# A change to a kernel

A Trainium2 kernel in raw Bass. Each change is traced through the code before it is run; then its result is given, and at the end why.

## The inputs

From the reference program:

~~~python
kernel_name = 'mk_conv_preact_d1_conv_nchw64_r2_b7154a'
_drawn_inputs = setup_inputs
def setup_inputs(seed: int=0):
    np.random.seed(seed)
    _w = jnp.asarray
    def _rec_inputs():
        import jax
        import jax.numpy as jnp
        _gk = jax.random.key(seed)
        x = -7.109e-05 + 0.9999 * jax.random.normal(jax.random.fold_in(_gk, 1), (16, 32, 128, 128), jnp.float32)
        return x
    x = _rec_inputs()
    def _L0_conv_setup():
        import jax, jax.numpy as jnp
        from jax import lax
        import numpy as np
        B, C, H, W = (16, 32, 128, 128)
        K = 3
        PAD = (K - 1) // 2
        key = jax.random.key(seed)
        ks = jax.random.split(key, 5)
        x = jax.random.normal(ks[0], (B, C, H, W), dtype=jnp.float32)
        w1 = jax.random.normal(ks[1], (C * K * K, C), dtype=jnp.float32) * 0.1
        b1 = jax.random.normal(ks[2], (C * K * K,), dtype=jnp.float32) * 0.1
        fscale = jax.random.normal(ks[3], (C,), dtype=jnp.float32) * 0.1
        conv_bias = jax.random.normal(ks[4], (C,), dtype=jnp.float32) * 0.1
        return {'x': x, 'w1': w1, 'b1': b1, 'fscale': fscale, 'conv_bias': conv_bias}
    _L0_conv_all = _L0_conv_setup()
    _L0_conv_in = {k: v for k, v in _L0_conv_all.items() if k in ('w1', 'b1', 'fscale', 'conv_bias')}
    del _L0_conv_all
    return {'x': x, 'L0_conv_w1': _L0_conv_in['w1'], 'L0_conv_b1': _L0_conv_in['b1'], 'L0_conv_fscale': _L0_conv_in['fscale'], 'L0_conv_conv_bias': _L0_conv_in['conv_bias']}
def setup_inputs(seed=0):
    import zlib
    import numpy as np
    out = dict(_drawn_inputs(seed))
    spreads = {}
    factors = {}
    for name, (base, spread) in spreads.items():
        noise = np.random.default_rng([zlib.crc32(name.encode()), seed]).standard_normal(out[name].shape)
        drawn = base * np.exp(spread * noise) if base else spread * noise
        out[name] = jnp.asarray(drawn.astype(out[name].dtype))
    for name, factor in factors.items():
        out[name] = (out[name] * factor).astype(out[name].dtype)
    return out
~~~

## The kernel

This version passes the check below. Parts that the changes do not touch are left out, as marked.

~~~python
from contextlib import ExitStack
import numpy as np
import concourse.bass as bass
from concourse import mybir
F32 = mybir.dt.float32
ALU = mybir.AluOpType
ACT = mybir.ActivationFunctionType
AX_X = mybir.AxisListType.X
B, C, H, W = 16, 32, 128, 128
TAPS = 3
PARITIES, ROWS, SLOTS = 2, 16, 4
HALF = ROWS * SLOTS
PARTS = PARITIES * HALF
GROUPS = C // SLOTS
STEP = ROWS - 2
BLOCKS = (H - 2) // STEP
COLS = W // PARITIES
STRIDE = COLS + 2
SPAN = BLOCKS * COLS
PAIRED = 7
HALVED = BLOCKS - PAIRED
BANK = 512
BANKS = 2
START = BANK - PAIRED * COLS
END = BANK + HALVED * COLS
LAID = BLOCKS * STRIDE
CONV_TILES = 3
WARM = 240
START_AHEAD, AHEAD = 4, 6
PIECES = ((0, 1), (1, BLOCKS))
IMAGE = H * W
EPS = 1e-5
TINY = 1e-18
SETS = TAPS * TAPS
MATRICES = GROUPS * TAPS
TRIPLES = HALF // TAPS
XBUFS, OBUFS = 5, 2
LOADS = 2
STORES = 2
FIRST_LOADS = 4
PAIR = 2
PAIRS = GROUPS // PAIR
INPUTS = TAPS * C + TAPS
_AT = {}
_N = 0
for _name, _width in (("average", PARTS), ("band", TAPS * HALF), ("turn", TAPS),
                      ("spread", INPUTS), ("phase", PARTS), ("counts", 1)):
    _AT[_name] = (_N, _N + _width)
    _N += _width
CONST_COLS = _N
def place():
    p = np.arange(PARTS)
    return p // HALF, p % HALF // SLOTS, p % SLOTS
def phases():
    _, row, slot = place()
    return (row + slot) % TAPS
def constants():
    parity, row, slot = place()
    phase = phases()
    own = slot[:, None] == np.arange(SLOTS)[None, :]
    same = slot[:, None] == slot[None, :]
    c = np.zeros((PARTS, CONST_COLS), np.float32)
    def put(name, value):
        a, b = _AT[name]
        c[:value.shape[0], a:b] = value.reshape(value.shape[0], -1)
    new = np.where(row < ROWS - STEP, COLS, SPAN).astype(np.float32) / np.float32(IMAGE)
    put("average", same * new[:, None])
    put("counts", (row >= ROWS - STEP).astype(np.float32))
    m = np.arange(HALF)
    near = ((slot[:, None] == m % SLOTS) & (np.abs(row[:, None] - m // SLOTS) <= 1)).astype(np.float32)
    band = np.stack([near, near, near], axis=1)
    band[:, 1] -= 2 * ((slot[:, None] == m % SLOTS) & (row[:, None] == m // SLOTS))
    put("band", band)
    giver_of = np.full(PARTS, TAPS)
    giver_of[:TAPS * C] = np.arange(TAPS * C) // C
    giver_of[TAPS * C:INPUTS] = np.arange(TAPS)
    put("turn", 1.0 - 2.0 * (giver_of[:, None] == np.arange(TAPS)))
    spread = np.zeros((PARTS, INPUTS), np.float32)
    for ph in range(TAPS):
        giver = (parity == 0) & (row == ph)
        spread[:, ph * C:(ph + 1) * C] = np.repeat(own & giver[:, None], GROUPS, axis=1)
        spread[:, TAPS * C + ph] = giver & (slot == 0)
    put("spread", spread)
    put("phase", row[:, None] == phase[None, :])
    return c
def lay_out_weights(w1, b1, fscale, conv_bias):
    _, _, slot = place()
    w = w1.reshape(SLOTS, GROUPS, TAPS, TAPS, SLOTS, GROUPS)
    b = b1.reshape(SLOTS, GROUPS, TAPS, TAPS)
    wr = np.zeros((TAPS, SLOTS, GROUPS, SLOTS, GROUPS, TAPS, TAPS), np.float32)
    br = np.zeros((TAPS, SLOTS, GROUPS, TAPS, TAPS), np.float32)
    for ph in range(TAPS):
        for q in range(TAPS):
# ... lines 94 to 101 left out
def lay_out_image(x):
    v = x.reshape(B, SLOTS, GROUPS, H, COLS, PARITIES)
    w = x.reshape(B, SLOTS, GROUPS, H, W)
    laid = np.zeros((B, PARITIES, ROWS, SLOTS, GROUPS, BLOCKS, STRIDE), np.float32)
    for k in range(PAIRED):
        rows = v[:, :, :, STEP * k:STEP * k + ROWS]
        laid[:, :, :, :, :, k, 1:1 + COLS] = rows.transpose(0, 5, 3, 1, 2, 4)
    for k in range(PAIRED, BLOCKS):
        rows = w[:, :, :, STEP * k:STEP * k + ROWS].transpose(0, 3, 1, 2, 4)
        laid[:, 0, :, :, :, k, 1:2 + COLS] = rows[..., :COLS + 1]
        laid[:, 1, :, :, :, k, 1:2 + COLS] = rows[..., :COLS - 2:-1]
    return laid.reshape(B, PARTS, GROUPS * LAID)
# ... lines 114 to 120 left out
        rows = slice(STEP * k + first, STEP * k + last)
# ... lines 122 to 127 left out
def build(nc, x, w1r, gate, const, out):
    with ExitStack() as ctx:
        def sb(name, shape, dt=F32):
            return ctx.enter_context(nc.sbuf_tensor(name, shape, dt))
        def ps(name, shape):
            return ctx.enter_context(nc.psum_tensor(name, shape, F32))
        def sem(name):
            return ctx.enter_context(nc.semaphore(name))
# ... lines 136 to 148 left out
        warm = sb("warm", [PARTS, 1])
        def const_of(name):
            a, b = _AT[name]
            return cst[:, a:b]
        xs = sb("xs", [PARTS, XBUFS, GROUPS, BLOCKS, STRIDE])
        taps = sb("taps", [PARTS, 2, MATRICES * HALF])
        outs = sb("outs", [PARTS, OBUFS, GROUPS, SPAN])
        linear = sb("linear", [PARTS, GROUPS, SPAN])
        pieces = sb("pieces", [PARTS, 2, GROUPS, len(PIECES), 6])
        row_stats = sb("row_stats", [PARTS, 2, GROUPS, 2])
        shift = sb("shift", [PARTS, 2, 2, GROUPS])
        moments = sb("moments", [PARTS, 2, GROUPS])
        square = sb("square", [PARTS, GROUPS])
        dev_mean = sb("dev_mean", [PARTS, GROUPS])
        factors = sb("factors", [PARTS, 2, GROUPS])
        numbers = sb("numbers", [PARTS, 2, 4, GROUPS])
        VAR, G1, GP, CB = range(4)
        inv_std = sb("inv_std", [PARTS, 2, GROUPS])
        roots = sb("roots", [PARTS, 2, GROUPS])
        beta = sb("beta", [PARTS, 2, GROUPS])
        slope = sb("slope", [PARTS, 2, 2, GROUPS])
        neg_f = factors[:, 0]
        def neg_mean_of(j):
            return shift[:, j % 2, 1]
        avg = sb("avg", [PARTS, GROUPS])
        avg_cols = sb("avg_cols", [PARTS, INPUTS])
        avg_rows = sb("avg_rows", [PARTS, SLOTS * (PARTS + 1)])
        sig = sb("sig", [PARTS, GROUPS * SETS])
        tap = sb("tap", [PARTS, GROUPS, SETS])
        conv_ps = ps("conv_ps", [128, CONV_TILES, BANKS * BANK])
        stat_ps = ps("stat_ps", [128, 512])
        dyn_ps = ps("dyn_ps", [128, 512])
        band_ps = dyn_ps[:, 128:128 + TAPS * HALF]
        mean_ps = stat_ps[:, 0:GROUPS]
        zstats_ps = stat_ps[:, GROUPS:3 * GROUPS]
        avg_ps = stat_ps[0:INPUTS, 128:128 + PARTS]
        sums_ps = dyn_ps[:, 0:GROUPS * SETS]
        first_loaded = [sem(f"first_loaded{k}") for k in range(FIRST_LOADS)]
        x_loaded = [[sem(f"x_loaded{b}_{h}") for h in range(LOADS)] for b in range(XBUFS)]
        outs_free = [sem(f"outs_free{b}") for b in range(OBUFS)]
        gates_loaded = sem("gates_loaded")
        weights_loaded = sem("weights_loaded")
        consts_loaded = sem("consts_loaded")
        ones_set = sem("ones_set")
        table_loaded = sem("table_loaded")
        sides_ready = sem("sides_ready")
        usable_ready = sem("usable_ready")
        parts_ready = sem("parts_ready")
        neg_f_ready = sem("neg_f_ready")
        inv_ready = sem("inv_ready")
        last_columns_set = sem("last_columns_set")
        pieces_done = sem("pieces_done")
        counted_ready = sem("counted_ready")
        rows_done = sem("rows_done")
        mean_half = sem("mean_half")
        mean_done = sem("mean_done")
        neg_mean_ready = sem("neg_mean_ready")
        dev_ready = sem("dev_ready")
        square_ready = sem("square_ready")
        moments_ready = sem("moments_ready")
        zstats_half = sem("zstats_half")
        zstats_done = sem("zstats_done")
        zstats_copied = sem("zstats_copied")
        r_ready = sem("r_ready")
        g1_ready = sem("g1_ready")
        roots_ready = sem("roots_ready")
        beta_ready = sem("beta_ready")
        factors_ready = sem("factors_ready")
# ... lines 217 to 240 left out
        block = ctx.enter_context(nc.Block())
        def at_least(eng, s, value):
            if value > 0:
                eng.wait_ge(s, value)
        def matrix_steps(images):
            return 0 if images == 0 else 1 + PAIRS + 2 * (images - 1)
        def wait_for_x(eng, i, g):
            if i == 0:
                per = GROUPS // FIRST_LOADS
                eng.wait_ge(first_loaded[g // per], 16)
            else:
                eng.wait_ge(x_loaded[i % XBUFS][g // (GROUPS // LOADS)], 16 * (i // XBUFS + (i % XBUFS > 0)))
        @block.sync
        def _(sp):
            def load(i):
                per = GROUPS // LOADS
                for h in range(LOADS):
                    if i >= XBUFS:
                        sp.wait_ge(product_ready, GROUPS * (i - XBUFS) + per * (h + 1))
                        sp.wait_ge(linear_ready, GROUPS * (i - XBUFS) + per * (h + 1))
                    sp.dma_start(xs[:, i % XBUFS, per * h:per * (h + 1)].rearrange("p g k w -> p (g k w)"),
                                 x[i][:, per * h * LAID:per * (h + 1) * LAID]).then_inc(x_loaded[i % XBUFS][h], 16)
            def load_first():
                per = GROUPS // FIRST_LOADS
                for k in range(FIRST_LOADS):
                    sp.dma_start(xs[:, 0, per * k:per * (k + 1)].rearrange("p g k w -> p (g k w)"),
                                 x[0][:, per * k * LAID:per * (k + 1) * LAID]).then_inc(first_loaded[k], 16)
            def store(i, first, count):
                sp.dma_start(out[i][:, first * SPAN:(first + count) * SPAN],
                             outs[:, i % OBUFS, first:first + count].rearrange("p g n -> p (g n)")
                             ).then_inc(outs_free[i % OBUFS], 16)
            load_first()
            sp.dma_start(gates[:].rearrange("p a g -> p (a g)"), gate).then_inc(gates_loaded, 16)
            sp.dma_start(cst[:], const).then_inc(consts_loaded, 16)
            sp.dma_start(w1s[:].rearrange("p s t -> p (s t)"), w1r).then_inc(weights_loaded, 16)
            for i in range(1, XBUFS):
                load(i)
            for i in range(B - 1):
                per = PAIRS // STORES
                for h in range(STORES):
                    sp.wait_ge(out_ready, PAIRS * i + per * (h + 1))
                    store(i, h * per * PAIR, per * PAIR)
                if i + XBUFS < B:
                    load(i + XBUFS)
            for k in range(PAIRS - 1):
                sp.wait_ge(out_ready, PAIRS * (B - 1) + k + 1)
                store(B - 1, k * PAIR, PAIR)
            for k in range(PAIR):
                sp.wait_ge(last_ready, k + 1)
                store(B - 1, (PAIRS - 1) * PAIR + k, 1)
            sp.wait_ge(outs_free[0], 16 * STORES * (B // 2))
            sp.wait_ge(outs_free[1], 16 * STORES * (B // 2 - 1) + 16 * (PAIRS - 1 + PAIR))
        @block.tensor
        def _(pe):
            pe.wait_ge(consts_loaded, 16)
            TOP, BOTTOM = slice(0, HALF), slice(HALF, PARTS)
            def average(rows, cols):
                return const_of("average")[rows, cols]
            def mean_even(j):
                pe.wait_ge(rows_done, j + 1)
                for cols in (TOP, BOTTOM):
                    nc.tensor.matmul(stat_ps[cols, 0:GROUPS], average(TOP, cols), row_stats[TOP, j % 2, :, 0],
                                     start=True, stop=False).then_inc(mean_half, 1)
            def mean_odd(j):
                pe.wait_ge(mean_half, 2 * (j - 1))
                for cols in (TOP, BOTTOM):
                    nc.tensor.matmul(stat_ps[cols, 0:GROUPS], average(BOTTOM, cols), row_stats[BOTTOM, j % 2, :, 0],
                                     start=False, stop=True).then_inc(mean_done, 1)
            def spread_even(j):
                pe.wait_ge(moments_ready, j + 1)
                for cols in (TOP, BOTTOM):
                    nc.tensor.matmul(stat_ps[cols, GROUPS:3 * GROUPS], average(TOP, cols),
                                     moments[TOP].rearrange("p a g -> p (a g)"),
                                     start=True, stop=False).then_inc(zstats_half, 1)
            def spread_odd(j):
                pe.wait_ge(zstats_half, 2 * j)
                for cols in (TOP, BOTTOM):
                    nc.tensor.matmul(stat_ps[cols, GROUPS:3 * GROUPS], average(BOTTOM, cols),
                                     moments[BOTTOM].rearrange("p a g -> p (a g)"),
                                     start=False, stop=True).then_inc(zstats_done, 1)
            def mean_whole(j):
                pe.wait_ge(rows_done, j + 1)
                nc.tensor.matmul(mean_ps, const_of("average"), row_stats[:, j % 2, :, 0],
                                 start=True, stop=True).then_inc(mean_done, 1)
            def spread_whole(j):
                pe.wait_ge(moments_ready, j + 1)
                nc.tensor.matmul(zstats_ps, const_of("average"), moments[:].rearrange("p a g -> p (a g)"),
                                 start=True, stop=True).then_inc(zstats_done, 1)
            def rows_of(rows, s, cols):
                return avg_rows[rows, s * PARTS + cols.start:s * PARTS + cols.stop]
            def averages_whole(j):
                pe.wait_ge(avg_cols_ready, j + 1)
                nc.tensor.matmul(avg_ps, avg_cols[TOP], const_of("phase")[TOP],
                                 start=True, stop=True).then_inc(avg_rows_done, 1)
            def dynamics_whole(j):
                pe.wait_ge(constants_set, 1)
                pe.wait_ge(weights_turned, TAPS)
                pe.wait_ge(avg_rows_ready, j + 1)
                for s in range(SLOTS):
                    ins = nc.tensor.matmul(sums_ps, rows_of(slice(0, INPUTS), s, slice(0, PARTS)), w1s[0:INPUTS, s],
                                           start=s == 0, stop=s == SLOTS - 1)
                ins.then_inc(dyn_done, 1)
            def averages(j):
                pe.wait_ge(avg_cols_ready, j + 1)
                for outs_of in (slice(0, HALF), slice(HALF, INPUTS)):
                    nc.tensor.matmul(stat_ps[outs_of, 128:128 + PARTS], avg_cols[TOP, outs_of], const_of("phase")[TOP],
                                     start=True, stop=True).then_inc(avg_rows_done, 1)
            def dynamics_first(j):
                at_least(pe, matrices_ready, matrix_steps(j))
                pe.wait_ge(avg_rows_ready, j + 1)
                for s in range(SLOTS):
                    for cols in (TOP, BOTTOM):
                        nc.tensor.matmul(sums_ps[cols], rows_of(TOP, s, cols), w1s[TOP, s],
                                         start=s == 0, stop=False).then_inc(dyn_half, 1)
            def dynamics_second(j):
                rest = slice(HALF, INPUTS)
                pe.wait_ge(dyn_half, 2 * SLOTS * j)
                for s in range(SLOTS):
                    for cols in (TOP, BOTTOM):
                        nc.tensor.matmul(sums_ps[cols], rows_of(rest, s, cols), w1s[rest, s],
                                         start=False, stop=s == SLOTS - 1).then_inc(dyn_done, 1)
            def tile(i, g, half):
                return conv_ps[half, (GROUPS * i + g) % CONV_TILES]
            def paired(i, g, given, taken, k, shift, start, stop):
                at = (TAPS * g + k) * HALF
                return nc.tensor.matmul(tile(i, g, taken)[:, START:BANK], taps[given, i % 2, at:at + HALF],
                                        xs[given, i % XBUFS, g, 0:PAIRED, 1 + shift:1 + shift + COLS],
                                        start=start, stop=stop)
            def halved(i, g, half, k, shift, start, stop):
                at = (TAPS * g + k) * HALF
                return nc.tensor.matmul(tile(i, g, half)[:, BANK:END], taps[half, i % 2, at:at + HALF],
                                        xs[half, i % XBUFS, g, PAIRED:BLOCKS, 1 + shift:1 + shift + COLS],
                                        start=start, stop=stop)
            def across_first(i, g):
                paired(i, g, TOP, BOTTOM, 2, 0, True, False)
                paired(i, g, BOTTOM, TOP, 0, 0, True, False)
            def across_second(i, g):
                paired(i, g, TOP, BOTTOM, 0, 1, False, False).then_inc(to_odd_done, 1)
                paired(i, g, BOTTOM, TOP, 2, -1, False, False).then_inc(to_even_done, 1)
            def own_halves(i, g):
                halved(i, g, TOP, 1, 0, True, False)
                halved(i, g, BOTTOM, 1, 0, True, False)
                halved(i, g, TOP, 2, -1, False, False)
                halved(i, g, BOTTOM, 0, -1, False, False)
                halved(i, g, TOP, 0, 1, False, True)
                halved(i, g, BOTTOM, 2, 1, False, True)
            def own_parity(i, g):
                n = GROUPS * i + g
                pe.wait_ge(to_even_done, n + 1)
                paired(i, g, TOP, TOP, 1, 0, False, True).then_inc(even_done, 1)
                pe.wait_ge(to_odd_done, n + 1)
                paired(i, g, BOTTOM, BOTTOM, 1, 0, False, True).then_inc(odd_done, 1)
            def chain(i, at):
                j = i + 1
# ... lines 395 to 418 left out
            def keep_warm(count):
                for _ in range(count):
                    nc.tensor.matmul(conv_ps[:, CONV_TILES - 1, BANK:BANK + WARM], const_of("average")[0:HALF],
                                     cst[0:HALF, 0:WARM], start=True, stop=True)
            mean_whole(0)
            spread_whole(0)
            keep_warm(3)
            pe.wait_ge(last_columns_set, 1)
            averages_whole(0)
            dynamics_whole(0)
# ... lines 429 to 432 left out
            for n, (i, g) in enumerate(tiles):
                chain(i, 2 * g)
                if i == 0 and g % PAIR == 0:
                    pe.wait_ge(matrices_ready, 1 + g // PAIR + 1)
                if i > 0 and g == 0:
                    pe.wait_ge(matrices_ready, matrix_steps(i + 1))
                pe.wait_ge(centred_ready, n + 1)
                at_least(pe, product_ready, n - CONV_TILES + 1)
                across_first(i, g)
                if n > 0:
# ... lines 443 to 446 left out
            own_parity(*tiles[-1])
        @block.vector
        def _(dve):
            def bn(j, g):
                wait_for_x(dve, j, g)
                for k, (a, b) in enumerate(PIECES):
                    ins = nc.vector.bn_stats(pieces[:, j % 2, g, k, :], xs[:, j % XBUFS, g, a:b, 1:1 + COLS])
                ins.then_inc(pieces_done, 1)
            def rows(j):
                dve.wait_ge(pieces_done, GROUPS * (j + 1))
                dve.wait_ge(counted_ready, j + 1)
                for g in range(GROUPS):
                    ins = nc.vector.bn_aggr(row_stats[:, j % 2, g, :], pieces[:, j % 2, g].rearrange("p h s -> p (h s)"))
                ins.then_inc(rows_done, 1)
            def kept_of(j):
                return taps[:, j % 2].rearrange("p (g k m) -> p g k m", k=TAPS, m=HALF)
            bands = band_ps.rearrange("p (k m) -> p k m", m=HALF)
            def whole_triples(j, first, last):
                shape = [PARTS, last - first, TAPS, TRIPLES, TAPS]
                values = tap[:, first:last].rearrange("p g (k q) -> p g k q", q=TAPS)
                nc.vector.tensor_tensor(
                    kept_of(j)[:, first:last, :, 0:TRIPLES * TAPS].rearrange("p g k (a q) -> p g k a q", q=TAPS),
                    bands[:, :, 0:TRIPLES * TAPS].rearrange("p k (a q) -> p k a q", q=TAPS).unsqueeze(1).to_broadcast(shape),
                    values.unsqueeze(3).to_broadcast(shape), ALU.mult).then_inc(matrices_ready, 1)
            def last_column(j):
                values = tap[:].rearrange("p g (k q) -> p g k q", q=TAPS)
                nc.vector.tensor_tensor(
                    kept_of(j)[:, :, :, HALF - 1],
                    bands[:, :, HALF - 1].unsqueeze(1).to_broadcast([PARTS, GROUPS, TAPS]),
                    values[:, :, :, (HALF - 1) % TAPS], ALU.mult).then_inc(matrices_ready, 1)
            def matrices(j):
                dve.wait_ge(tap_ready, j + 1)
                at_least(dve, even_done, GROUPS * (j - 1))
                at_least(dve, odd_done, GROUPS * (j - 1))
                whole_triples(j, 0, GROUPS)
                last_column(j)
            def first_matrices():
                dve.wait_ge(tap_ready, 1)
                last_column(0)
                for k in range(PAIRS):
                    whole_triples(0, PAIR * k, PAIR * (k + 1))
            def product(i, g):
                n = GROUPS * i + g
                if g == 0:
                    dve.wait_ge(beta_ready, i + 1)
                    at_least(dve, outs_free[i % OBUFS], 16 * STORES * (i // OBUFS))
                dve.wait_ge(even_done, n + 1)
                dve.wait_ge(odd_done, n + 1)
                nc.vector.scalar_tensor_tensor(
                    out=outs[:, i % OBUFS, g].rearrange("p (k w) -> p k w", w=COLS),
                    in0=xs[:, i % XBUFS, g, :, 1:1 + COLS], scalar=beta[:, i % 2, g:g + 1],
                    in1=conv_ps[:, n % CONV_TILES, START:END].rearrange("p (k w) -> p k w", w=COLS),
                    op0=ALU.add, op1=ALU.mult).then_inc(product_ready, 1)
            def add_last(g):
                dve.wait_ge(product_ready, GROUPS * (B - 1) + g + 1)
                dve.wait_ge(linear_ready, GROUPS * (B - 1) + g + 1)
                tile = outs[:, (B - 1) % OBUFS, g]
                nc.vector.tensor_tensor(tile, tile, linear[:, g], ALU.add).then_inc(last_ready, 1)
            for g in range(GROUPS):
                bn(0, g)
            dve.wait_ge(consts_loaded, 16)
            nc.vector.tensor_copy(band_ps, const_of("band")).then_inc(constants_set, 1)
            rows(0)
            nc.vector.tensor_copy(avg_cols[:, TAPS * C:], const_of("spread")[:, TAPS * C:]).then_inc(last_columns_set, 1)
            dve.wait_ge(neg_f_ready, 1)
            nc.vector.reciprocal(inv_neg_f[:], neg_f).then_inc(inv_ready, 1)
            for g in range(GROUPS):
                bn(1, g)
# ... lines 515 to 518 left out
            def bn_ahead(j, first, last):
                if j < B:
                    for g in range(first, last):
                        bn(j, g)
            for i in range(B):
# ... lines 524 to 542 left out
                else:
# ... lines 544 to 547 left out
                    bn_ahead(i + 3, 0, 1)
                    if stats:
                        rows(i + 2)
                    product(i, 2)
                    bn_ahead(i + 3, 1, 2)
                    product(i, 3)
                    bn_ahead(i + 3, 2, 3)
                    product(i, 4)
                    if nxt and i > 1:
                        matrices(i + 1)
                    bn_ahead(i + 3, 3, 4)
# ... lines 559 to 561 left out
                        matrices(2)
                    product(i, 6)
                    bn_ahead(i + 3, 5, AHEAD)
                    if i == B - 1:
                        add_last(GROUPS - 2)
                    product(i, 7)
            add_last(GROUPS - 1)
        @block.scalar
        def _(act):
            act.wait_ge(ones_set, 1)
            nc.scalar.activation(warm[:], ones[:, 0:1], ACT.Sigmoid).then_inc(table_loaded, 1)
            act.wait_ge(table_loaded, 1)
            def negative_mean(j):
                act.wait_ge(mean_done, j + 1 if j < 2 else 2 * j)
                nc.scalar.activation(neg_mean_of(j), mean_ps, ACT.Identity, scale=-1.0).then_inc(neg_mean_ready, 1)
            def fill_margins(j):
                act.wait_ge(neg_mean_ready, j + 1)
                for g in range(0, GROUPS, GROUPS // (FIRST_LOADS if j == 0 else LOADS)):
                    wait_for_x(act, j, g)
                between = xs[:, j % XBUFS].rearrange("p g k w -> p g (k w)")[:, :, STRIDE - 1:STRIDE * PAIRED + STRIDE - 1]
                between = between.rearrange("p g (k w) -> p g k w", w=STRIDE)[:, :, :, 0:2]
                nc.scalar.activation(between, neg_mean_of(j).unsqueeze(2).unsqueeze(3).to_broadcast(
                    [PARTS, GROUPS, PAIRED, 2]), ACT.Identity, scale=-1.0).then_inc(margins_ready, 1)
                nc.scalar.activation(xs[:, j % XBUFS, :, 0:BLOCKS:BLOCKS - 1, 0], neg_mean_of(j).unsqueeze(2).to_broadcast(
                    [PARTS, GROUPS, 2]), ACT.Identity, scale=-1.0).then_inc(margins_ready, 1)
            def centre(j, g):
                act.wait_ge(margins_ready, 2 * (j + 1))
                wait_for_x(act, j, g)
                whole = xs[:, j % XBUFS, g].rearrange("p k w -> p (k w)")
                nc.scalar.activation(whole, whole, ACT.Identity, bias=shift[:, j % 2, 1, g:g + 1]).then_inc(centred_ready, 1)
            def copy_stats(j):
                act.wait_ge(zstats_done, 2 * j + 1)
                nc.scalar.activation(numbers[:, j % 2, VAR], zstats_ps[:, GROUPS:], ACT.Identity,
                                     bias=eps[:, 0:1]).then_inc(zstats_copied, 1)
                nc.scalar.activation(dev_mean[:], zstats_ps[:, 0:GROUPS], ACT.Identity).then_inc(zstats_copied, 1)
            def copy_averages(j):
                act.wait_ge(avg_rows_done, 2 * j + 1)
                if j == 0:
                    act.wait_ge(rows_cleared, 1)
                nc.scalar.activation(avg_rows[0:INPUTS].rearrange("p (s w) -> p s w", w=PARTS + 1)[:, :, 0:PARTS:SLOTS],
                                     avg_ps.rearrange("p (m s) -> p s m", s=SLOTS),
                                     ACT.Identity).then_inc(avg_rows_ready, 1)
            def sigmoid(j):
                act.wait_ge(dyn_done, 2 * SLOTS * j + 1)
                at_least(act, tap_ready, j)
                nc.scalar.activation(sig[:], sums_ps, ACT.Sigmoid).then_inc(sig_ready, 1)
            def turn_weights():
                act.wait_ge(consts_loaded, 16)
                act.wait_ge(weights_loaded, 16)
                turned = w1s[:].rearrange("p s (g k q) -> p (s g) k q", k=TAPS, q=TAPS)
                for q in range(TAPS):
                    nc.scalar.activation(turned[:, :, 1, q], turned[:, :, 1, q], ACT.Identity,
                                         scale=const_of("turn")[:, q:q + 1]).then_inc(weights_turned, 1)
            def linear_part(i, g):
                n = GROUPS * i + g
                if g == 0:
                    act.wait_ge(gain_ready, i + 1)
                if g % PAIR == 0:
                    at_least(act, out_ready, PAIRS * (i - 1) + g // PAIR + 1)
                act.wait_ge(centred_ready, n + 1)
                nc.scalar.activation(linear[:, g], xs[:, i % XBUFS, g, :, 1:1 + COLS], ACT.Identity,
                                     bias=slope[:, i % 2, 1, g:g + 1], scale=slope[:, i % 2, 0, g:g + 1]).then_inc(linear_ready, 1)
            def count(j):
                act.wait_ge(consts_loaded, 16)
                act.wait_ge(pieces_done, GROUPS * (j + 1))
                nc.scalar.activation(pieces[:, j % 2, :, 1], pieces[:, j % 2, :, 1], ACT.Identity,
                                     scale=const_of("counts")).then_inc(counted_ready, 1)
            turn_weights()
            count(0)
# ... lines 631 to 645 left out
            for i in range(B):
                nxt, stats = i + 1 < B, i + 2 < B
                for g in range(GROUPS):
                    if nxt and g == (4 if i < 2 else 3):
                        copy_averages(i + 1)
                    if stats and g == (5 if i == 0 else 4):
                        count(i + 2)
                    if nxt and i > 1 and g == 5:
                        sigmoid(i + 1)
                    if stats and i > 0 and g == 6:
                        negative_mean(i + 2)
                        fill_margins(i + 2)
                    if i < 2 and g == 6:
                        sigmoid(i + 1)
                    if i == 0 and g == 7:
                        negative_mean(2)
                        fill_margins(2)
                    linear_part(i, g)
                    if nxt:
                        centre(i + 1, g)
                    if i == 0 and g == 1:
                        copy_stats(1)
                    if i == 1 and g == 0:
                        copy_stats(2)
                    if stats and i > 0 and g == 7:
                        copy_stats(i + 2)
        @block.gpsimd
        def _(pool):
            nc.gpsimd.memset(ones[:], 1.0).then_inc(ones_set, 1)
            nc.gpsimd.memset(minus_half[:], -0.5).then_inc(ones_set, 1)
            nc.gpsimd.memset(eps[:], EPS).then_inc(ones_set, 1)
            nc.gpsimd.memset(shift[:, :, 0], -1.0).then_inc(ones_set, 1)
            nc.gpsimd.memset(avg_rows[:], 0.0).then_inc(rows_cleared, 1)
            pool.wait_ge(gates_loaded, 16)
            nc.gpsimd.tensor_scalar(neg_fs[:], gates[:, 0], -1.0, None, ALU.mult).then_inc(sides_ready, 1)
            nc.gpsimd.tensor_scalar(above[:], gates[:, 0], TINY, None, ALU.is_ge).then_inc(sides_ready, 1)
            nc.gpsimd.tensor_scalar(below[:], gates[:, 0], -TINY, None, ALU.is_le).then_inc(sides_ready, 1)
            pool.wait_ge(sides_ready, 3)
            nc.gpsimd.tensor_tensor(usable[:], above[:], below[:], ALU.add).then_inc(usable_ready, 1)
            pool.wait_ge(usable_ready, 1)
            nc.gpsimd.tensor_tensor(neg_fs[:], neg_fs[:], usable[:], ALU.mult).then_inc(parts_ready, 1)
            nc.gpsimd.tensor_scalar(stand_in[:], usable[:], TINY, -TINY, ALU.mult, ALU.add).then_inc(parts_ready, 1)
            pool.wait_ge(parts_ready, 2)
            nc.gpsimd.tensor_tensor(neg_f, neg_fs[:], stand_in[:], ALU.add).then_inc(neg_f_ready, 1)
            pool.wait_ge(ones_set, 4)
            pool.wait_ge(consts_loaded, 16)
            pool.wait_ge(neg_f_ready, 1)
            pool.wait_ge(inv_ready, 1)
            def fill_sides():
                nc.gpsimd.tensor_tensor(neg_fcb[:], neg_f, gates[:, 1], ALU.mult).then_inc(factors_ready, 1)
                for k in range(2):
                    nc.gpsimd.tensor_copy(numbers[:, k, CB], gates[:, 1]).then_inc(sides_filled, 1)
                pool.wait_ge(factors_ready, 1)
                nc.gpsimd.tensor_tensor(factors[:, 1], neg_fcb[:], ones[:, 0:GROUPS], ALU.add).then_inc(sides_filled, 1)
                pool.wait_ge(sides_filled, 3)
            def deviation(j):
                pool.wait_ge(zstats_copied, 2 * (j + 1))
                nc.gpsimd.tensor_tensor(inv_std[:, j % 2], numbers[:, j % 2, VAR], minus_half[:], ALU.pow).then_inc(r_ready, 1)
            def second_moments(j):
                pool.wait_ge(rows_done, j + 1)
                pool.wait_ge(neg_mean_ready, j + 1)
                nc.gpsimd.tensor_tensor(moments[:, 0], row_stats[:, j % 2, :, 0], neg_mean_of(j),
                                        ALU.add).then_inc(dev_ready, 1)
                pool.wait_ge(dev_ready, j + 1)
                nc.gpsimd.tensor_tensor(square[:], moments[:, 0], moments[:, 0], ALU.mult).then_inc(square_ready, 1)
                pool.wait_ge(square_ready, j + 1)
                nc.gpsimd.tensor_tensor(moments[:, 1], row_stats[:, j % 2, :, 1], square[:], ALU.add).then_inc(moments_ready, 1)
            def average_columns(j):
                pool.wait_ge(r_ready, j + 1)
                nc.gpsimd.tensor_tensor(avg[:], dev_mean[:], inv_std[:, j % 2], ALU.mult).then_inc(avg_ready, 1)
                pool.wait_ge(avg_ready, j + 1)
                nc.gpsimd.tensor_tensor(avg_cols[:, 0:TAPS * C].rearrange("p (a g) -> p a g", g=GROUPS),
                                        const_of("spread")[:, 0:TAPS * C].rearrange("p (a g) -> p a g", g=GROUPS),
                                        avg[:].unsqueeze(1).to_broadcast([PARTS, TAPS * SLOTS, GROUPS]),
                                        ALU.mult).then_inc(avg_cols_ready, 1)
            def scales(j):
                n = numbers[:, j % 2]
                r = inv_std[:, j % 2].unsqueeze(1).to_broadcast([PARTS, 2, GROUPS])
                nc.gpsimd.tensor_tensor(n[:, G1:GP + 1], factors[:], r, ALU.mult).then_inc(g1_ready, 1)
                pool.wait_ge(g1_ready, j + 1)
                nc.gpsimd.tensor_tensor(roots[:], n[:, VAR:G1 + 1], r, ALU.mult).then_inc(roots_ready, 1)
                nc.gpsimd.tensor_tensor(slope[:, j % 2], n[:, GP:CB + 1], shift[:, j % 2], ALU.subtract).then_inc(gain_ready, 1)
                pool.wait_ge(roots_ready, j + 1)
                nc.gpsimd.tensor_tensor(beta[:, j % 2], roots[:, 0], inv_neg_f[:], ALU.mult).then_inc(beta_ready, 1)
            def scaled_taps(j):
                pool.wait_ge(sig_ready, j + 1)
                at_least(pool, matrices_ready, matrix_steps(j))
                nc.gpsimd.tensor_tensor(tap[:], sig[:].rearrange("p (g t) -> p g t", g=GROUPS),
                                        roots[:, 1].unsqueeze(2).to_broadcast([PARTS, GROUPS, SETS]),
                                        ALU.mult).then_inc(tap_ready, 1)
            def add_pair(i, k):
                n = GROUPS * i + PAIR * (k + 1)
                pool.wait_ge(product_ready, n)
                pool.wait_ge(linear_ready, n)
                tile = outs[:, i % OBUFS, PAIR * k:PAIR * (k + 1)].rearrange("p g n -> p (g n)")
                nc.gpsimd.tensor_tensor(tile, tile, linear[:, PAIR * k:PAIR * (k + 1)].rearrange("p g n -> p (g n)"),
                                        ALU.add).then_inc(out_ready, 1)
            second_moments(0)
            fill_sides()
            deviation(0)
            average_columns(0)
            scales(0)
            scaled_taps(0)
            second_moments(1)
            deviation(1)
            average_columns(1)
            for i in range(B):
                nxt, stats = i + 1 < B, i + 2 < B
                if nxt:
                    scales(i + 1)
                add_pair(i, 0)
                if nxt and i > 1:
                    scaled_taps(i + 1)
                if stats and i > 0:
                    second_moments(i + 2)
                if i < 2:
                    scaled_taps(i + 1)
                add_pair(i, 1)
                if i == 0:
                    second_moments(2)
                if stats and i > 0:
                    deviation(i + 2)
                    average_columns(i + 2)
                add_pair(i, 2)
                if i == 0:
                    deviation(2)
                    average_columns(2)
                if i < B - 1:
                    add_pair(i, 3)
def kernel(x, L0_conv_w1, L0_conv_b1, L0_conv_fscale, L0_conv_conv_bias):
    from concourse import bacc
    from concourse.bass_utils import run_bass_kernel_spmd
    w1r, gate = lay_out_weights(np.asarray(L0_conv_w1), np.asarray(L0_conv_b1), np.asarray(L0_conv_fscale),
                                np.asarray(L0_conv_conv_bias))
    arrays = {"x": lay_out_image(np.asarray(x)), "w1r": w1r, "gate": gate, "const": constants()}
    nc = bacc.Bacc("TRN2", target_bir_lowering=False, num_devices=1)
    ins = [nc.dram_tensor(n, a.shape, mybir.dt.from_np(a.dtype), kind="ExternalInput").ap() for n, a in arrays.items()]
    out = nc.dram_tensor("out", (B, PARTS, GROUPS * SPAN), F32, kind="ExternalOutput").ap()
    build(nc, *ins, out)
    return gather_image(run_bass_kernel_spmd(nc, [arrays], core_ids=[0]).results[0]["out"])
~~~

## The check

Each version is built for the chip and then run in the instruction-level simulator with its race detector on. The run must end, and the outputs must be finite and agree with the reference within bounds. A version can fail by a data race, a semaphore race, a deadlock, NaN or inf, wrong values, a read of memory that it has not written, or a refusal by the build. The simulator fills memory that was never written with NaN and refuses most reads of bytes that still belong to an earlier tile.

## Change 1, to the kernel above

~~~diff
--- before.py
+++ after.py
@@ -43,7 +43,7 @@
 INPUTS = TAPS * C + TAPS
 _AT = {}
 _N = 0
-for _name, _width in (("average", PARTS), ("band", TAPS * HALF), ("turn", TAPS),
+for _name, _width in (("average", PARTS), ("deviate", PARTS), ("band", TAPS * HALF), ("turn", TAPS),
                       ("spread", INPUTS), ("phase", PARTS), ("counts", 1)):
     _AT[_name] = (_N, _N + _width)
     _N += _width
@@ -65,6 +65,7 @@
         c[:value.shape[0], a:b] = value.reshape(value.shape[0], -1)
     new = np.where(row < ROWS - STEP, COLS, SPAN).astype(np.float32) / np.float32(IMAGE)
     put("average", same * new[:, None])
+    put("deviate", np.eye(PARTS, dtype=np.float32) - same * new[:, None])
     put("counts", (row >= ROWS - STEP).astype(np.float32))
     m = np.arange(HALF)
     near = ((slot[:, None] == m % SLOTS) & (np.abs(row[:, None] - m // SLOTS) <= 1)).astype(np.float32)
@@ -155,10 +156,9 @@
         outs = sb("outs", [PARTS, OBUFS, GROUPS, SPAN])
         linear = sb("linear", [PARTS, GROUPS, SPAN])
         pieces = sb("pieces", [PARTS, 2, GROUPS, len(PIECES), 6])
-        row_stats = sb("row_stats", [PARTS, 2, GROUPS, 2])
+        row_stats = sb("row_stats", [PARTS, 2, 3, GROUPS])
         shift = sb("shift", [PARTS, 2, 2, GROUPS])
         moments = sb("moments", [PARTS, 2, GROUPS])
-        square = sb("square", [PARTS, GROUPS])
         dev_mean = sb("dev_mean", [PARTS, GROUPS])
         factors = sb("factors", [PARTS, 2, GROUPS])
         numbers = sb("numbers", [PARTS, 2, 4, GROUPS])
@@ -181,6 +181,7 @@
         band_ps = dyn_ps[:, 128:128 + TAPS * HALF]
         mean_ps = stat_ps[:, 0:GROUPS]
         zstats_ps = stat_ps[:, GROUPS:3 * GROUPS]
+        dev_ps = stat_ps[:, 3 * GROUPS:4 * GROUPS]
         avg_ps = stat_ps[0:INPUTS, 128:128 + PARTS]
         sums_ps = dyn_ps[:, 0:GROUPS * SETS]
         first_loaded = [sem(f"first_loaded{k}") for k in range(FIRST_LOADS)]
@@ -203,8 +204,8 @@
         mean_half = sem("mean_half")
         mean_done = sem("mean_done")
         neg_mean_ready = sem("neg_mean_ready")
-        dev_ready = sem("dev_ready")
-        square_ready = sem("square_ready")
+        zeros_set = sem("zeros_set")
+        dev_done = sem("dev_done")
         moments_ready = sem("moments_ready")
         zstats_half = sem("zstats_half")
         zstats_done = sem("zstats_done")
@@ -296,36 +297,49 @@
             TOP, BOTTOM = slice(0, HALF), slice(HALF, PARTS)
             def average(rows, cols):
                 return const_of("average")[rows, cols]
+            def deviate(rows, cols):
+                return const_of("deviate")[rows, cols]
+            def kinds_of(j, rows):
+                return row_stats[rows, j % 2].rearrange("p a g -> p (a g)")
             def mean_even(j):
                 pe.wait_ge(rows_done, j + 1)
+                pe.wait_ge(zstats_copied, 2 * j)
                 for cols in (TOP, BOTTOM):
-                    nc.tensor.matmul(stat_ps[cols, 0:GROUPS], average(TOP, cols), row_stats[TOP, j % 2, :, 0],
+                    nc.tensor.matmul(stat_ps[cols, 0:3 * GROUPS], average(TOP, cols), kinds_of(j, TOP),
+                                     start=True, stop=False).then_inc(mean_half, 1)
+                for cols in (TOP, BOTTOM):
+                    nc.tensor.matmul(dev_ps[cols], deviate(TOP, cols), row_stats[TOP, j % 2, 0],
                                      start=True, stop=False).then_inc(mean_half, 1)
             def mean_odd(j):
-                pe.wait_ge(mean_half, 2 * (j - 1))
+                pe.wait_ge(mean_half, 4 * (j - 1))
                 for cols in (TOP, BOTTOM):
-                    nc.tensor.matmul(stat_ps[cols, 0:GROUPS], average(BOTTOM, cols), row_stats[BOTTOM, j % 2, :, 0],
+                    nc.tensor.matmul(stat_ps[cols, 0:3 * GROUPS], average(BOTTOM, cols), kinds_of(j, BOTTOM),
                                      start=False, stop=True).then_inc(mean_done, 1)
+                for cols in (TOP, BOTTOM):
+                    nc.tensor.matmul(dev_ps[cols], deviate(BOTTOM, cols), row_stats[BOTTOM, j % 2, 0],
+                                     start=False, stop=True).then_inc(dev_done, 1)
             def spread_even(j):
-                pe.wait_ge(moments_ready, j + 1)
+                pe.wait_ge(moments_ready, 2 * (j + 1))
                 for cols in (TOP, BOTTOM):
-                    nc.tensor.matmul(stat_ps[cols, GROUPS:3 * GROUPS], average(TOP, cols),
-                                     moments[TOP].rearrange("p a g -> p (a g)"),
-                                     start=True, stop=False).then_inc(zstats_half, 1)
+                    nc.tensor.matmul(zstats_ps[cols], average(TOP, cols), moments[TOP].rearrange("p a g -> p (a g)"),
+                                     start=False, stop=False).then_inc(zstats_half, 1)
             def spread_odd(j):
                 pe.wait_ge(zstats_half, 2 * j)
                 for cols in (TOP, BOTTOM):
-                    nc.tensor.matmul(stat_ps[cols, GROUPS:3 * GROUPS], average(BOTTOM, cols),
-                                     moments[BOTTOM].rearrange("p a g -> p (a g)"),
+                    nc.tensor.matmul(zstats_ps[cols], average(BOTTOM, cols), moments[BOTTOM].rearrange("p a g -> p (a g)"),
                                      start=False, stop=True).then_inc(zstats_done, 1)
             def mean_whole(j):
+                pe.wait_ge(zeros_set, 1)
                 pe.wait_ge(rows_done, j + 1)
-                nc.tensor.matmul(mean_ps, const_of("average"), row_stats[:, j % 2, :, 0],
+                at_least(pe, zstats_copied, 2 * j)
+                nc.tensor.matmul(stat_ps[:, 0:3 * GROUPS], const_of("average"), kinds_of(j, slice(0, PARTS)),
                                  start=True, stop=True).then_inc(mean_done, 1)
+                nc.tensor.matmul(dev_ps, const_of("deviate"), row_stats[:, j % 2, 0],
+                                 start=True, stop=True).then_inc(dev_done, 1)
             def spread_whole(j):
-                pe.wait_ge(moments_ready, j + 1)
+                pe.wait_ge(moments_ready, 2 * (j + 1))
                 nc.tensor.matmul(zstats_ps, const_of("average"), moments[:].rearrange("p a g -> p (a g)"),
-                                 start=True, stop=True).then_inc(zstats_done, 1)
+                                 start=False, stop=True).then_inc(zstats_done, 1)
             def rows_of(rows, s, cols):
                 return avg_rows[rows, s * PARTS + cols.start:s * PARTS + cols.stop]
             def averages_whole(j):
@@ -456,7 +470,7 @@
                 dve.wait_ge(pieces_done, GROUPS * (j + 1))
                 dve.wait_ge(counted_ready, j + 1)
                 for g in range(GROUPS):
-                    ins = nc.vector.bn_aggr(row_stats[:, j % 2, g, :], pieces[:, j % 2, g].rearrange("p h s -> p (h s)"))
+                    ins = nc.vector.bn_aggr(row_stats[:, j % 2, 0:3:2, g], pieces[:, j % 2, g].rearrange("p h s -> p (h s)"))
                 ins.then_inc(rows_done, 1)
             def kept_of(j):
                 return taps[:, j % 2].rearrange("p (g k m) -> p g k m", k=TAPS, m=HALF)
@@ -574,6 +588,9 @@
             def negative_mean(j):
                 act.wait_ge(mean_done, j + 1 if j < 2 else 2 * j)
                 nc.scalar.activation(neg_mean_of(j), mean_ps, ACT.Identity, scale=-1.0).then_inc(neg_mean_ready, 1)
+                act.wait_ge(dev_done, j + 1 if j < 2 else 2 * j)
+                nc.scalar.activation(moments[:, 0], dev_ps, ACT.Identity).then_inc(moments_ready, 1)
+                nc.scalar.activation(moments[:, 1], dev_ps, ACT.Square).then_inc(moments_ready, 1)
             def fill_margins(j):
                 act.wait_ge(neg_mean_ready, j + 1)
                 for g in range(0, GROUPS, GROUPS // (FIRST_LOADS if j == 0 else LOADS)):
@@ -675,6 +692,7 @@
             nc.gpsimd.memset(minus_half[:], -0.5).then_inc(ones_set, 1)
             nc.gpsimd.memset(eps[:], EPS).then_inc(ones_set, 1)
             nc.gpsimd.memset(shift[:, :, 0], -1.0).then_inc(ones_set, 1)
+            nc.gpsimd.memset(row_stats[:, :, 1], 0.0).then_inc(zeros_set, 1)
             nc.gpsimd.memset(avg_rows[:], 0.0).then_inc(rows_cleared, 1)
             pool.wait_ge(gates_loaded, 16)
             nc.gpsimd.tensor_scalar(neg_fs[:], gates[:, 0], -1.0, None, ALU.mult).then_inc(sides_ready, 1)
@@ -701,15 +719,6 @@
             def deviation(j):
                 pool.wait_ge(zstats_copied, 2 * (j + 1))
                 nc.gpsimd.tensor_tensor(inv_std[:, j % 2], numbers[:, j % 2, VAR], minus_half[:], ALU.pow).then_inc(r_ready, 1)
-            def second_moments(j):
-                pool.wait_ge(rows_done, j + 1)
-                pool.wait_ge(neg_mean_ready, j + 1)
-                nc.gpsimd.tensor_tensor(moments[:, 0], row_stats[:, j % 2, :, 0], neg_mean_of(j),
-                                        ALU.add).then_inc(dev_ready, 1)
-                pool.wait_ge(dev_ready, j + 1)
-                nc.gpsimd.tensor_tensor(square[:], moments[:, 0], moments[:, 0], ALU.mult).then_inc(square_ready, 1)
-                pool.wait_ge(square_ready, j + 1)
-                nc.gpsimd.tensor_tensor(moments[:, 1], row_stats[:, j % 2, :, 1], square[:], ALU.add).then_inc(moments_ready, 1)
             def average_columns(j):
                 pool.wait_ge(r_ready, j + 1)
                 nc.gpsimd.tensor_tensor(avg[:], dev_mean[:], inv_std[:, j % 2], ALU.mult).then_inc(avg_ready, 1)
@@ -740,13 +749,11 @@
                 tile = outs[:, i % OBUFS, PAIR * k:PAIR * (k + 1)].rearrange("p g n -> p (g n)")
                 nc.gpsimd.tensor_tensor(tile, tile, linear[:, PAIR * k:PAIR * (k + 1)].rearrange("p g n -> p (g n)"),
                                         ALU.add).then_inc(out_ready, 1)
-            second_moments(0)
             fill_sides()
             deviation(0)
             average_columns(0)
             scales(0)
             scaled_taps(0)
-            second_moments(1)
             deviation(1)
             average_columns(1)
             for i in range(B):
@@ -756,13 +763,9 @@
                 add_pair(i, 0)
                 if nxt and i > 1:
                     scaled_taps(i + 1)
-                if stats and i > 0:
-                    second_moments(i + 2)
                 if i < 2:
                     scaled_taps(i + 1)
                 add_pair(i, 1)
-                if i == 0:
-                    second_moments(2)
                 if stats and i > 0:
                     deviation(i + 2)
                     average_columns(i + 2)
~~~

### Trace

1. The diff, hunk by hunk.
- Constants: a PARTS-wide "deviate" block, identity minus `average`, joins `cst`.
- Buffers: `row_stats` becomes [PARTS, 2, 3, GROUPS] (kinds: mean, a middle row, variance); `square` goes.
- PSUM: `dev_ps = stat_ps[:, 24:32]`, next to `mean_ps` 0:8, `zstats_ps` 8:24 and `avg_ps` 128:256, all in `stat_ps`.
- Semaphores: `dev_ready` and `square_ready` go; `zeros_set` and `dev_done` come.
- Tensor queue: the mean matmuls write columns 0:24; deviate matmuls with `start=True` follow; the spread matmuls change to `start=False`; new waits on `zstats_copied` and `zeros_set`; `moments_ready` counts two per image.
- Vector queue: `bn_aggr` writes `row_stats[:, j % 2, 0:3:2, g]`.
- Scalar queue: `negative_mean` also waits `dev_done` and writes both `moments` rows.
- Pool queue: a memset of `row_stats[:, :, 1]`; `second_moments` and its four call sites go.

2. Constants. `_AT` is computed from the widths, so `put` and `const_of` find the shifted columns. `deviate` applied to the row means gives row mean minus image mean for the same slot, which is what Pool formed before. `const` is sized from `constants()`. `cst`'s declaration is in the left-out lines; with `CONST_COLS` it would follow. The growth is 512 bytes per partition.

3. `row_stats`. Does anything read the middle row before a write? `memset(row_stats[:, :, 1], 0.0)` covers both slots, and `mean_whole` waits `zeros_set` 1 before its read; later matmuls follow on the same tensor queue. `0:3:2` writes kinds 0 and 2 with a step of 8 elements: mean and variance, distinct bytes from the memset. Reuse: `rows(j+2)` waits `counted_ready` j+3, and `count(j+2)` sits on the scalar queue behind `negative_mean(j)`, which waited for `dev_done`. For j=0, `count(2)` comes at i=0, g=5. The rewrite is ordered.

4. Counts. `mean_done` is 1 after image 0, 2 after image 1, then grows by two: 4 at j=2, matching `2 * j`. `dev_done` grows identically. `mean_half` now gets four per split image: 4 at j=2, and `4 * (j - 1)` is 4. `moments_ready` reaches 2(j+1) after both writes. These thresholds agree.

5. Could `zstats_copied` 2j stop the tensor queue for ever? `copy_stats(j-1)` supplies it. For j=2 that is `copy_stats(1)` at i=0, g=1, before `negative_mean(2)` at g=7. For j=3, `copy_stats(2)` at i=1, g=0 precedes `negative_mean(3)` at g=6. At the end, j=15: `copy_stats(14)` runs at i=12, g=7 and `negative_mean(15)` at i=13, g=6. `chain` and the prologue around image 1 are partly left out; the printed lines show no cycle.

6. `moments` reuse: does `negative_mean(j)` overwrite operands still being read by spread j-1? `copy_stats(j-1)` waits the final `zstats_done` of that image, and it comes earlier on the same in-order scalar queue. The write follows the read. Identity and Square are ordinary activation functions reading PSUM and writing SBUF.

7. Now the bank shared by the groups. `stat_ps` is [128, 512] fp32, 2 KiB per partition, so all its views lie in one bank. `mean_whole(0)` issues:
 - matmul to columns 0:24, `start=True`, `.then_inc(mean_done, 1)`;
 - matmul to `dev_ps` 24:32, `start=True`, `.then_inc(dev_done, 1)`.
The scalar queue has `act.wait_ge(mean_done, j + 1 ...)`, then a read of `mean_ps`, and only afterwards `act.wait_ge(dev_done, ...)`. What orders the deviate write against the read of `mean_ps`?

8. For j=0 the first matmul raises `mean_done` to 1, which releases the scalar read of columns 0:8. The deviate matmul has no wait between it and the mean matmul, and nothing orders it before or after that read. It writes columns 24:32 of the same bank on all 128 partitions. The columns are disjoint, but the Trainium skill's PSUM page states that a TensorE write and a ScalarE read of one bank and quadrant collide even at disjoint columns, and that the guard must be by bank and quadrant rather than by address. `dev_done` orders only the later two activations. So this pair is unordered.

9. Does the split form avoid it? For j=2, `mean_odd` raises `mean_done` to 4 with its two mean matmuls, then issues two deviate matmuls to the TOP and BOTTOM quadrants. The scalar wait at 4 releases the `mean_ps` read while both may be running. The same pair recurs for every image through j=15.

10. Was the kernel before the change ordered here? There the last increment of `mean_done` came from the final matmul of the group, and the next write to the bank, the spread, waited on `moments_ready`, whose Pool producer waited on `neg_mean_ready`. In the other bank, `dynamics_first` waits `matrices_ready` although `band_ps` and `sums_ps` have disjoint columns; that wait protects the bank only. The new deviate matmul has no such wait.

11. The accumulation flags. `spread_whole(0)` uses `start=False` on 8:24 and relies on the zeros and row variances left there by the mean matmul being added to. By the same page, a first matmul clears the written bits over the entire 2 KiB bank of the quadrants it writes. The deviate matmul with `start=True` therefore clears the bits of 8:24 set just before. The spread then overwrites: columns 8:16 still receive the mean deviation, since zeros were there, but 16:24 receive only the average squared deviation and lose the average row variance.

12. The split form is worse. Between `mean_even` and `mean_odd`, the deviate matmuls clear the bits of columns 0:24, so the odd-half mean matmuls overwrite the even-half partial sums. The mean then holds only the BOTTOM half. The deviate sums themselves survive: no later `start=True` falls between their two halves in the printed functions. `VAR` feeds `inv_std` through a power of -0.5, so on a chip this fault would leave the outputs finite and far off.

13. Remaining places. `copy_stats` reads after the final spread matmul, and `averages` waits on `avg_cols_ready`, which follows those copies; those stay ordered. Removing `second_moments` leaves no wait on `dev_ready` or `square_ready`. `neg_mean_ready` is still consumed by `fill_margins`.

14. Weighing. Two faults stand. The lost accumulation is a fault on every schedule. The deviate matmul's write to `stat_ps` against the scalar read of `mean_ps` is unordered on every schedule too, and is met at image 0, with the race detector on, before any output exists. The forecast is a PSUM bank conflict reported first.

Verdict before the run: it fails with a data race (chance of passing: 4 in 100).

### Result

The version failed with a data race.

~~~text
PsumBankConflict: PSUM bank conflict (core 0): Activation READ(stat_ps) and the earlier PE WRITE(stat_ps) both use PSUM bank 6, partitions 0-31, and nothing orders them: the earlier instruction is PE instruction #2 and engine Activation is only synchronized with PE instructions through #1.
Prior Instruction I-211 :  PE Matmult out=[dt.float32@stat_ps_set+24:[[512, 128], [1, 8]]] in=[dt.float32@row_stats_set:[[48, 128], [1, 8]], dt.float32@cst_set+128:[[679, 128], [1, 128]]] start_tensor_calc=True stop_tensor_calc=True tile_size=(128, 128) tile_position=(0, 0)  update:S[dev_done]++1
Current Instruction I-3937 : ACT Activation wait:S[mean_done]>=1 out=[dt.float32@shift_set+8:[[32, 128], [1, 8]]] in=[dt.float32@stat_ps_set:[[512, 128], [1, 8]], 0, -1, 0] func=ActivationFunctionType.Identity  update:S[neg_mean_ready]++1
~~~

## Why change 1 failed

Another version passed the same check. Against the failing version (the hunks that bear on the fault; 4 others are left out):

~~~diff
--- before.py
+++ after.py
@@ -299,22 +298,20 @@
                 return const_of("average")[rows, cols]
             def deviate(rows, cols):
                 return const_of("deviate")[rows, cols]
-            def kinds_of(j, rows):
-                return row_stats[rows, j % 2].rearrange("p a g -> p (a g)")
             def mean_even(j):
                 pe.wait_ge(rows_done, j + 1)
                 pe.wait_ge(zstats_copied, 2 * j)
                 for cols in (TOP, BOTTOM):
-                    nc.tensor.matmul(stat_ps[cols, 0:3 * GROUPS], average(TOP, cols), kinds_of(j, TOP),
+                    nc.tensor.matmul(mean_ps[cols], average(TOP, cols), row_stats[TOP, j % 2, 0],
                                      start=True, stop=False).then_inc(mean_half, 1)
                 for cols in (TOP, BOTTOM):
                     nc.tensor.matmul(dev_ps[cols], deviate(TOP, cols), row_stats[TOP, j % 2, 0],
-                                     start=True, stop=False).then_inc(mean_half, 1)
+                                     start=False, stop=False).then_inc(mean_half, 1)
             def mean_odd(j):
                 pe.wait_ge(mean_half, 4 * (j - 1))
                 for cols in (TOP, BOTTOM):
-                    nc.tensor.matmul(stat_ps[cols, 0:3 * GROUPS], average(BOTTOM, cols), kinds_of(j, BOTTOM),
-                                     start=False, stop=True).then_inc(mean_done, 1)
+                    nc.tensor.matmul(mean_ps[cols], average(BOTTOM, cols), row_stats[BOTTOM, j % 2, 0],
+                                     start=False, stop=False).then_inc(mean_done, 1)
                 for cols in (TOP, BOTTOM):
                     nc.tensor.matmul(dev_ps[cols], deviate(BOTTOM, cols), row_stats[BOTTOM, j % 2, 0],
                                      start=False, stop=True).then_inc(dev_done, 1)
@@ -322,23 +319,28 @@
                 pe.wait_ge(moments_ready, 2 * (j + 1))
                 for cols in (TOP, BOTTOM):
                     nc.tensor.matmul(zstats_ps[cols], average(TOP, cols), moments[TOP].rearrange("p a g -> p (a g)"),
+                                     start=True, stop=False)
+                    nc.tensor.matmul(zstats_ps[cols, GROUPS:], average(TOP, cols), row_stats[TOP, j % 2, 1],
                                      start=False, stop=False).then_inc(zstats_half, 1)
             def spread_odd(j):
                 pe.wait_ge(zstats_half, 2 * j)
                 for cols in (TOP, BOTTOM):
                     nc.tensor.matmul(zstats_ps[cols], average(BOTTOM, cols), moments[BOTTOM].rearrange("p a g -> p (a g)"),
+                                     start=False, stop=False)
+                    nc.tensor.matmul(zstats_ps[cols, GROUPS:], average(BOTTOM, cols), row_stats[BOTTOM, j % 2, 1],
                                      start=False, stop=True).then_inc(zstats_done, 1)
             def mean_whole(j):
-                pe.wait_ge(zeros_set, 1)
                 pe.wait_ge(rows_done, j + 1)
                 at_least(pe, zstats_copied, 2 * j)
-                nc.tensor.matmul(stat_ps[:, 0:3 * GROUPS], const_of("average"), kinds_of(j, slice(0, PARTS)),
-                                 start=True, stop=True).then_inc(mean_done, 1)
+                nc.tensor.matmul(mean_ps, const_of("average"), row_stats[:, j % 2, 0],
+                                 start=True, stop=False).then_inc(mean_done, 1)
                 nc.tensor.matmul(dev_ps, const_of("deviate"), row_stats[:, j % 2, 0],
-                                 start=True, stop=True).then_inc(dev_done, 1)
+                                 start=False, stop=True).then_inc(dev_done, 1)
             def spread_whole(j):
                 pe.wait_ge(moments_ready, 2 * (j + 1))
                 nc.tensor.matmul(zstats_ps, const_of("average"), moments[:].rearrange("p a g -> p (a g)"),
+                                 start=True, stop=False)
+                nc.tensor.matmul(zstats_ps[:, GROUPS:], const_of("average"), row_stats[:, j % 2, 1],
                                  start=False, stop=True).then_inc(zstats_done, 1)
             def rows_of(rows, s, cols):
                 return avg_rows[rows, s * PARTS + cols.start:s * PARTS + cols.stop]
@@ -582,13 +584,12 @@
             add_last(GROUPS - 1)
         @block.scalar
         def _(act):
-            act.wait_ge(ones_set, 1)
+            act.wait_ge(ones_set, 4)
             nc.scalar.activation(warm[:], ones[:, 0:1], ACT.Sigmoid).then_inc(table_loaded, 1)
             act.wait_ge(table_loaded, 1)
             def negative_mean(j):
-                act.wait_ge(mean_done, j + 1 if j < 2 else 2 * j)
+                act.wait_ge(dev_done, j + 1 if j < 2 else 2 * j)
                 nc.scalar.activation(neg_mean_of(j), mean_ps, ACT.Identity, scale=-1.0).then_inc(neg_mean_ready, 1)
-                act.wait_ge(dev_done, j + 1 if j < 2 else 2 * j)
                 nc.scalar.activation(moments[:, 0], dev_ps, ACT.Identity).then_inc(moments_ready, 1)
                 nc.scalar.activation(moments[:, 1], dev_ps, ACT.Square).then_inc(moments_ready, 1)
             def fill_margins(j):
~~~

Rule (Trainium skill's PSUM page, restated by the message): two engines on one PSUM bank and quadrant must be ordered, even at disjoint columns.

`mean_ps` (columns 0:8) and `dev_ps` (24:32) are views of `stat_ps`, one 2 KiB bank. `mean_whole(0)` issues the mean matmul, which increments `mean_done`, then the `dev_ps` matmul, which increments `dev_done`. `negative_mean(0)` does `act.wait_ge(mean_done, ...)` and reads `mean_ps`; its wait on `dev_done` comes after that read. At the read, Activation is synchronized through PE instruction #1, while I-211, instruction #2, writes `stat_ps_set+24`. Nothing orders the pair.

The repair moves the `dev_done` wait before the first read. In the whole form one increment follows the last deviate matmul; in the split form 2j counts both. That orders the pair, so it cures the fault and does not merely silence the check. In the passing kernel `mean_done` came from the last mean matmul; for image 0 the following spread waited on `moments_ready`, whose Pool producer waited on `neg_mean_ready`.

A chip would be harmed when the two overlap: the skill page reports `PSUM_COLLISION` and mostly wrong read data, disjoint columns included.

The trace in hindsight. The forecast was right. Steps 7 and 8 decided it, and the message names the same read and the same matmul at image 0.

False, step 3: `0:3:2` steps 16 elements, two kinds of `GROUPS` = 8, not 8; the bytes are still distinct from the memset. False, step 9: TOP and BOTTOM are not quadrants but halves of 64 partitions, two quadrants each.

Step 10's "that wait protects the bank only" holds for what the wait alone orders. `matrices_ready` also follows the sigmoid's read of `sums_ps`, through `tap_ready` and `sig_ready`, but `avg_rows_ready` already orders that read, because `copy_averages(j)` sits behind `sigmoid(j - 1)` on the scalar queue.

The second fault, steps 11 and 12, was not shown by the run, which reports only the conflict. The passing version lacks it: deviate uses `start=False`, and spread starts afresh and adds the row variance itself.

Steps 5, 10, 12 and 13 rest partly on the left-out `chain`. Step 13 omits `eps`: with `second_moments` gone, its order reached the scalar queue through `zeros_set`; the repair drops that and waits `ones_set` 4 instead.

To carry over. When a matmul is added to a PSUM bank and quadrant that another engine reads, check that waits order each read after that matmul or that matmul after the read, whatever the columns, and that a second `start=True` does not clear bits an open sum needs.
